# A change to a kernel

A Trainium2 kernel in Tile. Each change is traced through the code before it is run; then its result is given, and at the end why.

## The inputs

From the reference program:

~~~python
kernel_name = 'mk_seq_preln_d2_jaxref_r8_d271b7'
~~~

The reference program's inputs, by name, type and shape:

~~~text
L0_attn_u: float32 [8, 512, 128]
L0_attn_W_in: float32 [128, 128]
L0_attn_W_out: float32 [128, 128]
L0_attn_Wp: float32 [384, 128]
L0_attn_bp: float32 [384]
L0_attn_alpha_log: float32 [128]
L0_attn_delta_bias: float32 [128]
L0_attn_log_gamma: float32 []
L0_ffn_W: float32 [8, 128, 128]
L0_ffn_b: float32 [8, 128]
L0_ffn_logits: float32 [8]
L0_ffn_u: float32 [8]
L1_attn_ln_g: float32 [128]
L1_attn_ln_b: float32 [128]
L1_attn_w_qkvb: float32 [128, 512]
L1_attn_b_qkvb: float32 [512]
L1_attn_w_out: float32 [128, 128]
L1_attn_b_out: float32 [128]
L1_ffn_w_router: float32 [128, 8]
L1_ffn_w1: float32 [8, 128, 512]
L1_ffn_b1: float32 [8, 512]
L1_ffn_w2: float32 [8, 512, 128]
L1_ffn_b2: float32 [8, 128]
~~~

## The kernel

This version passes the check below.

~~~python
from contextlib import ExitStack
import concourse.bass as bass
import concourse.tile as tile
from concourse import mybir
from concourse.masks import make_identity
from concourse._compat import with_exitstack
F32 = mybir.dt.float32
U32 = mybir.dt.uint32
AF = mybir.ActivationFunctionType
ALU = mybir.AluOpType
AX = mybir.AxisListType
P = 128
NH = 16
DH = 8
TC = 64
HALF = TC // 2
BL = 4
NR = 2 * DH
NE = 8
NHB = 4
SQUARINGS = 24
TINY = 1e-30
LN_EPS = 1e-5
NORM_EPS = 1e-6
EPS_A = 1e-4
EPS = 1e-12
@with_exitstack
def seq_kernel(
    ctx: ExitStack,
    tc: tile.TileContext,
    u: bass.AP,
    W_in: bass.AP,
    W_out: bass.AP,
    Wp: bass.AP,
    bp: bass.AP,
    alpha_log: bass.AP,
    delta_bias: bass.AP,
    log_gamma: bass.AP,
    ffn_W: bass.AP,
    ffn_b: bass.AP,
    ffn_logits: bass.AP,
    ffn_u: bass.AP,
    ln_g: bass.AP,
    ln_b: bass.AP,
    w_qkvb: bass.AP,
    b_qkvb: bass.AP,
    w_out: bass.AP,
    b_out: bass.AP,
    w_router: bass.AP,
    w1: bass.AP,
    b1: bass.AP,
    w2: bass.AP,
    b2: bass.AP,
    out: bass.AP,
):
    nc = tc.nc
    B, T, D = u.shape
    NT = B // 2
    NG = T // TC
    N = B * TC
    NB = N // BL
    HN = N // 2
    QB = B // 2
    const = ctx.enter_context(tc.tile_pool(name="const", bufs=1))
    pipe = ctx.enter_context(tc.tile_pool(name="pipe", bufs=1))
    small = ctx.enter_context(tc.tile_pool(name="small", bufs=2))
    scanp = ctx.enter_context(tc.tile_pool(name="scan", bufs=2))
    dram = ctx.enter_context(tc.tile_pool(name="dram", bufs=2, space=bass.MemoryType.DRAM))
    ps_mm = ctx.enter_context(tc.tile_pool(name="ps_mm", bufs=2, space=bass.MemoryType.PSUM))
    ps_st = ctx.enter_context(tc.tile_pool(name="ps_st", bufs=1, space=bass.MemoryType.PSUM))
    ps_h = ctx.enter_context(tc.tile_pool(name="ps_h", bufs=2, space=bass.MemoryType.PSUM))
    ps_o = ctx.enter_context(tc.tile_pool(name="ps_o", bufs=2, space=bass.MemoryType.PSUM))
    def ctile(shape, name, dtype=F32):
        return const.tile(shape, dtype, tag=name, name=name)
    def ptile(shape, tag, bufs=1, dtype=F32):
        return pipe.tile(shape, dtype, tag=tag, name=tag, bufs=bufs)
    def stile(shape, tag, dtype=F32):
        return small.tile(shape, dtype, tag=tag, name=tag)
    def mm_tile():
        return ps_mm.tile([P, N], F32, tag="mm", name="mm")
    def ph_tile():
        return ps_h.tile([P, N], F32, tag="ph", name="ph")
    def po_tile():
        return ps_o.tile([P, N], F32, tag="po", name="po")
    def of_sequence(tile_, g, dram_):
        v = tile_.rearrange("p (h c) d -> p h c d", c=2)
        for b in range(B):
            rows_b = slice(b % QB * HALF, (b % QB + 1) * HALF)
            yield (
                v[rows_b, :, b // QB, :],
                dram_[b, g * TC : (g + 1) * TC, :].rearrange("(h t) d -> t h d", h=2),
            )
    def load_x(g):
        x = ptile([P, NT, D], "x", 2)
        for dst, src in of_sequence(x, g, u):
            nc.sync.dma_start(dst, src)
        return x
    w_both = ptile([P, 2, P], "hid", 2 * NHB)
    nc.sync.dma_start(w_both[:, 0, :], W_in)
    nc.sync.dma_start(w_both[:, 1, :], W_out)
    first_x = load_x(0)
    wp_raw = ptile([P, 3, D], "hid", 2 * NHB)
    nc.sync.dma_start(wp_raw, Wp.rearrange("(c p) d -> p c d", p=P))
    R_BP, R_AL, R_DB, R_G, R_B, R_QKVB, R_B1 = 0, 3, 4, 5, 6, 7, 11
    n_rows = R_B1 + NE * NHB
    rows = ptile([n_rows, P], "hid", 2 * NHB)
    nc.scalar.dma_start(rows[R_BP : R_BP + 3], bp.rearrange("(c p) -> c p", p=P))
    for r, v in ((R_AL, alpha_log), (R_DB, delta_bias), (R_G, ln_g), (R_B, ln_b)):
        nc.scalar.dma_start(rows[r : r + 1], v.rearrange("(c p) -> c p", p=P))
    nc.scalar.dma_start(rows[R_QKVB : R_QKVB + 4], b_qkvb.rearrange("(c p) -> c p", p=P))
    nc.scalar.dma_start(rows[R_B1:], b1.rearrange("e (c p) -> (e c) p", p=P))
    lg_col = ctile([P, 1], "lg_col")
    nc.scalar.dma_start(lg_col, log_gamma.to_broadcast([P, 1]))
    pick = ctile([P, 2, NE], "pick")
    nc.scalar.dma_start(pick[:, 0, :], ffn_logits.partition_broadcast(P))
    nc.scalar.dma_start(pick[:, 1, :], ffn_u.partition_broadcast(P))
    wqkvb = ctile([P, 4 * P], "wqkvb")
    nc.sync.dma_start(wqkvb, w_qkvb)
    wo = ctile([P, P], "wo")
    nc.sync.dma_start(wo, w_out)
    wr = ctile([P, NE], "wr")
    nc.sync.dma_start(wr, w_router)
    b2_sb = ctile([NE, D], "b2_sb")
    nc.sync.dma_start(b2_sb, b2)
    bout_bc = ctile([P, D], "bout_bc")
    nc.sync.dma_start(bout_bc, b_out.partition_broadcast(P))
    w1_sb = ctile([P, NE, NHB * P], "w1_sb")
    w2_sb = ctile([P, NE, NHB, D], "w2_sb")
    for h in range(2):
        e = slice(h * NE // 2, (h + 1) * NE // 2)
        nc.sync.dma_start(w1_sb[:, e], w1[e].rearrange("e d f -> d e f"))
        nc.sync.dma_start(w2_sb[:, e], w2[e].rearrange("e (c p) o -> p e c o", p=P))
    ident = ctile([P, P], "ident")
    make_identity(nc, ident)
    ones = ptile([P, P], "hid", 2 * NHB)
    nc.vector.memset(ones, 1.0)
    mhalf = ctile([P, NT], "mhalf")
    nc.vector.memset(mhalf, -0.5)
    eps_col = ctile([P, 1], "eps_col")
    nc.vector.memset(eps_col, EPS)
    head_ones = ctile([P, P], "head_ones")
    nc.gpsimd.memset(head_ones, 1.0)
    for base_, step in ((0, 1), (DH - 1, -1)):
        nc.gpsimd.affine_select(
            out=head_ones.rearrange("p (h i) -> p h i", i=DH),
            in_=head_ones.rearrange("p (h i) -> p h i", i=DH),
            pattern=[[-DH * step, NH], [0, DH]],
            compare_op=ALU.is_ge,
            fill=0.0,
            base=base_,
            channel_multiplier=step,
        )
    iota8i = ctile([P, NE], "iota8i", U32)
    nc.gpsimd.iota(iota8i, pattern=[[1, NE]], base=0, channel_multiplier=0)
    iota8 = ctile([P, NE], "iota8")
    nc.vector.tensor_copy(iota8, iota8i)
    iotapi = ctile([P, 1], "iotapi", U32)
    nc.gpsimd.iota(iotapi, pattern=[[0, 1]], base=0, channel_multiplier=1)
    iotap = ctile([P, 1], "iotap")
    nc.vector.tensor_copy(iotap, iotapi)
    st = [ps_st.tile([P, N], F32, tag=f"st{i}", name=f"st{i}") for i in range(2)]
    NS = DH * B * (BL + 1)
    def terms(n):
        return st[n % 2][:, 0:NS].rearrange("p (jb s) -> p jb s", s=BL + 1)
    def w_of(n):
        return st[n % 2][:, NS : NS + B * BL].rearrange("p (b t) -> p b t", t=BL)
    u_16 = st[1][:, NS + B * BL : NS + 5 * B * BL].rearrange("p (b t) -> p b t", b=B)
    nc.vector.memset(st[0], 0.0)
    nc.vector.memset(st[1], 0.0)
    t_mats = []
    for i in range(2):
        t_mats.append(ctile([P, NB, BL * BL], f"tmat{i}"))
        nc.gpsimd.memset(t_mats[i], 0.0)
    so = ctile([P, 26 * HN], "so")
    decay = ctile([P, B, TC + 1], "decay")
    nc.vector.memset(decay[:, :, 0:1], 0.0)
    wT = ctile([P, 5, P], "wT")
    pw = mm_tile()
    for c in range(3):
        nc.tensor.transpose(pw[:, c * P : (c + 1) * P], wp_raw[:, c, :], ident)
    nc.tensor.transpose(pw[:, 3 * P : 4 * P], w_both[:, 0, :], ident)
    nc.vector.tensor_copy(wT[:, 0:4, :], pw.rearrange("p (c k) -> p c k", k=P))
    pr = mm_tile()
    nc.tensor.transpose(pr[:, 0:P], w_both[:, 1, :], ident)
    nc.tensor.transpose(pr[:, P : P + n_rows], rows, ident[:n_rows, :n_rows])
    nc.vector.tensor_copy(wT[:, 4, :], pr[:, 0:P])
    cols = ctile([P, n_rows], "cols")
    nc.vector.tensor_copy(cols, pr[:, P : P + n_rows])
    def col(r):
        return cols[:, r : r + 1]
    dbias = ctile([P, 1], "dbias")
    nc.vector.tensor_add(dbias, col(R_BP), col(R_DB))
    nbq = ctile([P, 1], "nbq")
    nc.vector.tensor_scalar_mul(nbq, col(R_QKVB), -1.0)
    def softplus(dst, absx, relux):
        nc.scalar.activation(absx, absx, AF.Exp, scale=-1.0)
        nc.scalar.activation(absx, absx, AF.Ln, bias=1.0)
        nc.gpsimd.tensor_add(dst, absx, relux)
    nalpha = ctile([P, 1], "nalpha")
    sp_a = ctile([P, 2], "sp_a")
    nc.scalar.preload_act_table_set("natural_log_exp_and_others")
    nc.scalar.activation(sp_a[:, 0:1], col(R_AL), AF.Abs)
    nc.vector.tensor_scalar_max(sp_a[:, 1:2], col(R_AL), 0.0)
    softplus(nalpha, sp_a[:, 0:1], sp_a[:, 1:2])
    nc.vector.tensor_scalar_mul(nalpha, nalpha, -1.0)
    pk = ctile([P, 6], "pk")
    sc = ctile([P, NE], "sc")
    ex = ctile([P, NE], "ex")
    nc.vector.tensor_reduce(pk[:, 0:1], pick[:, 0, :], AX.X, ALU.max)
    nc.vector.tensor_scalar_sub(sc, pick[:, 0, :], pk[:, 0:1])
    nc.scalar.activation(ex, sc, AF.Exp)
    nc.vector.tensor_reduce(pk[:, 1:2], ex, AX.X, ALU.add)
    nc.scalar.activation(pk[:, 2:3], pk[:, 1:2], AF.Ln)
    nc.vector.tensor_scalar_sub(sc, sc, pk[:, 2:3])
    nc.scalar.activation(ex, pick[:, 1, :], AF.Ln)
    nc.scalar.activation(ex, ex, AF.Ln, scale=-1.0)
    nc.vector.tensor_sub(sc, sc, ex)
    top = ctile([P, 8], "top")
    topi = ctile([P, 8], "topi", U32)
    nc.vector.max(out=top, in_=sc)
    nc.vector.max_index(out=topi, in_max=top, in_values=sc)
    nc.vector.tensor_copy(pk[:, 3:4], topi[:, 0:1])
    nc.vector.scalar_tensor_tensor(pk[:, 4:5], pk[:, 3:4], float(D), iotap, ALU.mult, ALU.add)
    w_row = ctile([P, 1], "w_row", U32)
    nc.vector.tensor_copy(w_row, pk[:, 4:5])
    b_row = ctile([P, 1], "b_row", U32)
    nc.vector.tensor_copy(b_row, topi[:, 0:1])
    wsel = ctile([P, D], "wsel")
    bsel = ctile([P, D], "bsel")
    for dst, src, row in (
        (wsel, ffn_W.rearrange("e d f -> (e d) f"), w_row),
        (bsel, ffn_b, b_row),
    ):
        nc.gpsimd.indirect_dma_start(
            out=dst[:, :],
            out_offset=None,
            in_=src,
            in_offset=bass.IndirectOffsetOnAxis(ap=row[:, :1], axis=0),
        )
    sp = ctile([P, 24], "sp")
    smax, rmax, tr0, rtr, sums, lam, sig = (sp[:, i : i + 2] for i in (0, 2, 4, 6, 8, 12, 14))
    nc.vector.tensor_reduce(smax, w_both, AX.X, ALU.max, apply_absolute_value=True)
    pm = ph_tile()
    nc.tensor.transpose(pm[0:2, 0:P], smax, ident)
    diag = ctile([2, 4], "diag")
    nc.vector.tensor_reduce(diag[:, 0:1], pm[0:2, 0:P], AX.X, ALU.max)
    nc.vector.tensor_scalar(diag[:, 2:4], ident[0:2, 0:2], diag[:, 0:1], None, ALU.mult)
    pm = ph_tile()
    nc.tensor.matmul(pm[:, 0:2], lhsT=ones[0:2, :], rhs=diag[:, 2:4], start=True, stop=True)
    nc.vector.tensor_scalar_max(smax, pm[:, 0:2], TINY)
    nc.vector.reciprocal(rmax, smax)
    a0 = ptile([P, 2, P], "x3")
    sq_tmp = ptile([P, 2, P], "xne")
    def over_both(v):
        return v.unsqueeze(2).to_broadcast([P, 2, P])
    def trace_of(dst, src, masks):
        nc.vector.tensor_mul(sq_tmp, src, masks)
        part = stile([P, 2], "part")
        nc.vector.tensor_reduce(part, sq_tmp, AX.X, ALU.add)
        pt = ph_tile()
        nc.tensor.matmul(pt[:, 0:2], lhsT=ones, rhs=part, start=True, stop=True)
        nc.vector.tensor_scalar_max(dst, pt[:, 0:2], TINY)
    def squared(src):
        pq = ph_tile()
        for i in range(2):
            nc.tensor.matmul(
                pq[:, i * P : (i + 1) * P], lhsT=src[:, i, :], rhs=src[:, i, :], start=True, stop=True
            )
        return pq[:, 0 : 2 * P].rearrange("p (i k) -> p i k", k=P)
    eye_both = ident.unsqueeze(1).to_broadcast([P, 2, P])
    cur = ptile([P, 2, P], "part", 2)
    nc.vector.tensor_mul(cur, w_both, over_both(rmax))
    for step in range(SQUARINGS + 1):
        sq = squared(cur)
        cur = a0 if step == 0 else ptile([P, 2, P], "part", 2)
        if step % 3 == 0:
            nc.vector.tensor_copy(cur, sq)
            trace_of(tr0 if step == 0 else rtr, cur, eye_both)
            nc.vector.reciprocal(rtr, tr0 if step == 0 else rtr)
            nc.vector.tensor_mul(cur, cur, over_both(rtr))
        else:
            nc.vector.tensor_copy(cur, sq)
    trace_of(sums, cur, a0)
    trace_of(rtr, cur, eye_both)
    nc.vector.reciprocal(rtr, rtr)
    nc.vector.tensor_mul(lam, sums, rtr)
    nc.vector.tensor_mul(lam, lam, tr0)
    half = ctile([P, 2], "half")
    nc.vector.memset(half, 0.5)
    nc.gpsimd.tensor_tensor(sig, lam, half, ALU.pow)
    nc.gpsimd.tensor_mul(sig, sig, smax)
    nc.gpsimd.tensor_scalar_max(sig, sig, 1.0)
    gain = ctile([P, 1], "gain")
    nc.gpsimd.tensor_mul(gain, sig[:, 0:1], sig[:, 1:2])
    nc.vector.reciprocal(gain, gain)
    nc.scalar.activation(lg_col, lg_col, AF.Exp)
    nc.gpsimd.tensor_mul(gain, gain, lg_col)
    def statistics(src, part="b"):
        st = stile([P, NT, 6], "st" + part)
        mv = stile([P, NT, 2], "mv" + part)
        for i in range(NT):
            nc.vector.bn_stats(st[:, i, :], src[:, i, :])
            nc.vector.bn_aggr(mv[:, i, :], st[:, i, :])
        rstd = stile([P, NT], "rstd" + part)
        nc.gpsimd.tensor_scalar_add(rstd, mv[:, :, 1], LN_EPS)
        nc.gpsimd.tensor_tensor(rstd, rstd, mhalf, ALU.pow)
        return mv, rstd
    def normalised(src, mv, rstd, part="b"):
        shift = stile([P, NT], "shift" + part)
        nc.vector.scalar_tensor_tensor(shift, mv[:, :, 0], -1.0, rstd, ALU.mult, ALU.mult)
        xn = ptile([P, NT, D], "xn" + part)
        for i in range(NT):
            nc.scalar.activation(
                xn[:, i, :], src[:, i, :], AF.Identity, bias=shift[:, i : i + 1], scale=rstd[:, i : i + 1]
            )
        return xn
    def transposed(xn, psum=mm_tile):
        pt = psum()
        for i in range(NT):
            nc.tensor.transpose(pt[:, i * P : (i + 1) * P], xn[:, i, :], ident)
        return pt
    def project(weights, xT):
        pt = mm_tile()
        nc.tensor.matmul(pt, lhsT=weights, rhs=xT, start=True, stop=True)
        return pt
    def tokens_out(xT, weights, psum=mm_tile):
        pt = psum()
        for i in range(NT):
            nc.tensor.matmul(
                pt[:, i * P : (i + 1) * P], lhsT=xT[:, i * P : (i + 1) * P], rhs=weights, start=True, stop=True
            )
        return pt.rearrange("p (i d) -> p i d", d=D)
    def over_tiles(v):
        return v.unsqueeze(1).to_broadcast([P, NT, D])
    z_prev = None
    def ssm(x):
        nonlocal z_prev
        mv, rstd = statistics(x)
        xT = ptile([P, N], "xT")
        nc.scalar.copy(xT, transposed(normalised(x, mv, rstd)))
        pd = project(wT[:, 0, :], xT)
        t1 = ptile([P, N], "a1")
        t2 = ptile([P, N], "a2")
        nc.vector.tensor_scalar(t2, pd, dbias, 0.0, ALU.add, ALU.max)
        nc.scalar.preload_act_table_set("natural_log_exp_and_others")
        nc.scalar.activation(t1, pd, AF.Abs, bias=dbias)
        softplus(t1, t1, t2)
        nc.scalar.activation(t1, t1, AF.Exp, scale=nalpha)
        nc.vector.tensor_scalar_min(t1, t1, 1.0 - EPS_A)
        tb = ptile([P, N], "a3")
        nc.scalar.activation(tb, project(wT[:, 1, :], xT), AF.Tanh, bias=col(R_BP + 1))
        tcc = ptile([P, N], "a4")
        nc.scalar.activation(tcc, project(wT[:, 2, :], xT), AF.Tanh, bias=col(R_BP + 2))
        pu = project(wT[:, 3, :], xT)
        a2 = ptile([P, N], "a5")
        nc.scalar.activation(a2, t1, AF.Square)
        r = ptile([P, N], "a6")
        nc.scalar.activation(r, tb, AF.Square)
        p = ptile([P, N], "a7")
        nc.scalar.activation(p, tcc, AF.Square)
        nc.gpsimd.tensor_add(p, p, a2)
        nc.gpsimd.tensor_mul(a2, a2, r)
        d = t2
        nc.vector.tensor_sub(d, p, r)
        nc.vector.tensor_mul(d, d, d)
        nc.vector.scalar_tensor_tensor(d, a2, 4.0, d, ALU.mult, ALU.add)
        nc.scalar.activation(d, d, AF.Ln, bias=eps_col)
        nc.scalar.activation(d, d, AF.Exp, scale=0.5)
        nc.gpsimd.tensor_add(p, p, r)
        nc.vector.tensor_add(p, p, d)
        nc.vector.tensor_scalar(p, p, 0.5, EPS, ALU.mult, ALU.add)
        nc.vector.tensor_scalar_max(p, p, 1.0)
        nc.scalar.activation(p, p, AF.Ln)
        nc.scalar.activation(p, p, AF.Exp, scale=-0.5)
        def by_half(v):
            return v.rearrange("p (h b t) -> p h b t", h=2, b=B)
        def steps_of(v):
            return v.rearrange("p b (h t) -> p h b t", h=2)
        nc.vector.tensor_mul(steps_of(decay[:, :, 1:]), by_half(t1), by_half(p))
        nc.gpsimd.tensor_mul(tb, tb, p)
        nc.gpsimd.tensor_mul(tcc, tcc, p)
        drive = ptile([P, B, TC + 1], "drive")
        nc.vector.tensor_mul(steps_of(drive[:, :, 1:]), by_half(tb), by_half(pu))
        z = ptile([P, B, TC + 1], "z")
        if z_prev is None:
            nc.vector.memset(drive[:, :, 0:1], 0.0)
        else:
            nc.vector.tensor_copy(drive[:, :, 0:1], z_prev[:, :, TC : TC + 1])
        nc.vector.tensor_tensor_scan(
            z.rearrange("p b t -> p (b t)"),
            decay.rearrange("p b t -> p (b t)"),
            drive.rearrange("p b t -> p (b t)"),
            0.0,
            ALU.mult,
            ALU.add,
        )
        z_prev = z
        nc.gpsimd.tensor_mul(by_half(r), by_half(tcc), steps_of(z[:, :, 0:TC]))
        x1 = ptile([P, NT, D], "x1")
        nc.vector.scalar_tensor_tensor(x1, tokens_out(r, wT[:, 4, :]), gain, x, ALU.mult, ALU.add)
        return x1
    def linear(x1):
        mv, rstd = statistics(x1)
        xT = ptile([P, N], "xT")
        nc.vector.tensor_copy(xT, transposed(normalised(x1, mv, rstd)))
        x1b = ptile([P, NT, D], "a3")
        nc.gpsimd.tensor_add(x1b, x1, over_tiles(bsel))
        x2 = ptile([P, NT, D], "x2")
        nc.vector.tensor_add(x2, tokens_out(xT, wsel), x1b)
        return x2
    def by_block(v):
        return v.rearrange("p (k t) -> p k t", t=BL)
    def delta_in(g, x2):
        mv, rstd = statistics(x2)
        rstd2 = stile([P, NT], "rstd2")
        nc.gpsimd.tensor_mul(rstd2, rstd, rstd)
        nc.gpsimd.tensor_mul(rstd2, rstd2, mv[:, :, 1])
        nc.gpsimd.tensor_scalar_add(rstd2, rstd2, LN_EPS)
        nc.gpsimd.tensor_tensor(rstd2, rstd2, mhalf, ALU.pow)
        xin = normalised(x2, mv, rstd)
        xh = ptile([P, NT, D], "x1")
        for i in range(NT):
            nc.scalar.mul(xh[:, i, :], xin[:, i, :], rstd2[:, i : i + 1])
        base = ptile([P, NT, D], "base", 2)
        nc.gpsimd.tensor_add(base, x2, xin)
        nc.gpsimd.tensor_add(base, base, over_tiles(bout_bc))
        nT = ptile([P, N], "a1")
        nc.scalar.activation(nT, transposed(xh), AF.Identity, bias=col(R_B), scale=col(R_G))
        kn = ptile([P, N], "kn")
        n2 = ptile([P, N], "a2")
        pk_ = project(wqkvb[:, P : 2 * P], nT)
        nc.scalar.activation(kn, pk_, AF.Identity, bias=col(R_QKVB + 1))
        nc.scalar.activation(n2, pk_, AF.Square, bias=col(R_QKVB + 1))
        pn = project(head_ones, n2)
        nc.vector.tensor_scalar_max(n2, pn, NORM_EPS * NORM_EPS)
        nc.scalar.activation(n2, n2, AF.Ln)
        nc.scalar.activation(n2, n2, AF.Exp, scale=-0.5)
        nc.gpsimd.tensor_mul(kn, kn, n2)
        qn = ptile([P, N], "qn")
        nc.scalar.activation(qn, project(wqkvb[:, 0:P], nT), AF.Identity, bias=nbq, scale=-1.0)
        beta = ptile([P, N], "beta")
        nc.scalar.activation(beta, project(wqkvb[:, 3 * P : 4 * P], nT), AF.Sigmoid, bias=col(R_QKVB + 3))
        vals = ptile([P, N], "vals", 2)
        nc.scalar.activation(
            vals, project(wqkvb[:, 2 * P : 3 * P], nT), AF.Identity, bias=col(R_QKVB + 2)
        )
        scratch = dram.tile([2, 2, P, HN], F32, tag="scratch", name="scratch")
        for x, src in enumerate((qn, kn)):
            nc.sync.dma_start(
                scratch[x].rearrange("h p c -> p h c"), src.rearrange("p (h c) -> p h c", h=2)
            )
        kb, qb, bb = by_block(kn), by_block(qn), by_block(beta)
        pa, pb, pc, pd = (ptile([P, N], t) for t in ("a3", "a4", "a5", "a6"))
        nc.gpsimd.tensor_mul(pa, qn, kn)
        pb, pc, pd = by_block(pb), by_block(pc), by_block(pd)
        nc.gpsimd.tensor_mul(pd[:, :, 0:3], kb[:, :, 1:4], kb[:, :, 0:3])
        nc.gpsimd.tensor_mul(pd[:, :, 3:4], kb[:, :, 3:4], kb[:, :, 0:1])
        nc.gpsimd.tensor_mul(pc[:, :, 2:4], kb[:, :, 2:4], kb[:, :, 0:2])
        nc.gpsimd.tensor_mul(pc[:, :, 0:2], qb[:, :, 2:4], kb[:, :, 0:2])
        nc.gpsimd.tensor_mul(pb[:, :, 0:3], qb[:, :, 1:4], kb[:, :, 0:3])
        nc.gpsimd.tensor_mul(pb[:, :, 3:4], qb[:, :, 3:4], kb[:, :, 0:1])
        tm = t_mats[g % 2]
        planes = ptile([P, 2 * N + N // 2], "planes", 2)
        flat = lambda v: v.rearrange("p k t -> p (k t)")
        a1 = ptile([P, NB, 4], "a7")
        an = ptile([P, NB, 4], "a1")
        a2, n2_ = an[:, :, 0:2], an[:, :, 2:4]
        ps = by_block(project(head_ones, flat(pd)))
        nc.scalar.copy(a1, ps)
        ps = by_block(project(head_ones, flat(pc)))
        nc.scalar.copy(a2, ps[:, :, 2:4])
        nc.scalar.copy(planes[:, 2 * N :].rearrange("p (k t) -> p k t", t=2), ps[:, :, 0:2])
        nc.scalar.mul(tm[:, :, 0 : BL * BL : BL + 1], bb, -1.0)
        nc.gpsimd.tensor_mul(a1[:, :, 0:3], a1[:, :, 0:3], bb[:, :, 1:4])
        nc.gpsimd.tensor_mul(a1[:, :, 3:4], a1[:, :, 3:4], bb[:, :, 3:4])
        nc.gpsimd.tensor_mul(a2, a2, bb[:, :, 2:4])
        nc.gpsimd.tensor_mul(tm[:, :, 4:15:5], a1[:, :, 0:3], bb[:, :, 0:3])
        nc.gpsimd.tensor_mul(n2_, a1[:, :, 1:3], a1[:, :, 0:2])
        nc.gpsimd.tensor_sub(n2_, a2, n2_)
        nc.gpsimd.tensor_mul(tm[:, :, 8:14:5], n2_, bb[:, :, 0:2])
        nc.gpsimd.tensor_mul(a2[:, :, 1:2], a2[:, :, 1:2], a1[:, :, 0:1])
        nc.gpsimd.tensor_mul(n2_[:, :, 0:1], n2_[:, :, 0:1], a1[:, :, 2:3])
        nc.gpsimd.tensor_sub(a1[:, :, 3:4], a1[:, :, 3:4], a2[:, :, 1:2])
        nc.gpsimd.tensor_sub(a1[:, :, 3:4], a1[:, :, 3:4], n2_[:, :, 0:1])
        nc.gpsimd.tensor_mul(tm[:, :, 12:13], a1[:, :, 3:4], bb[:, :, 0:1])
        nc.scalar.copy(planes[:, 0:N], project(head_ones, pa))
        nc.scalar.copy(planes[:, N : 2 * N], project(head_ones, flat(pb)))
        return scratch, vals, planes, base
    n_block = 0
    def delta_rule(g, scratch, vals, planes):
        nonlocal n_block
        tm = t_mats[g % 2].rearrange("p (h b k) s -> p h b k s", h=2, b=B)
        xo = ptile([P, N], "xo", 2)
        upd = ptile([P, N], "upd")
        for h in range(2):
            cols_h = slice(h * HN, (h + 1) * HN)
            kq = scanp.tile([P, NR * HN], F32, tag="kq", name="kq")
            xq, xk = h, 1 - h
            q0, w0, v0 = ((0, 9, 17), (18, 8, 8))[h]
            for x, src in ((xq, scratch[0, h]), (xk, scratch[1, h])):
                spread = bass.AP(src.tensor, src.offset, [[DH * HN, NH], [0, DH], [1, DH * HN]])
                nc.sync.dma_start(kq[:, x * DH * HN : (x + 1) * DH * HN], spread)
            nc.sync.dma_start(so[:, v0 * HN : (v0 + 1) * HN], vals[:, cols_h])
            kq_v = kq.rearrange("p (x jb t) -> p x jb t", x=2, t=HALF)
            kq_k = kq_v[:, xk].rearrange("p (j b) t -> p j b t", b=B)
            so_0 = so[:, 9 * h * HN : 9 * h * HN + 1]
            so_v = bass.AP(
                so_0.tensor,
                so_0.offset,
                [list(so_0.ap[0]), [9 * HN, 2], [HALF, DH * B], [1, HALF]],
            )
            so_r = so[:, w0 * HN : (w0 + 9) * HN].rearrange("p (r b t) -> p b t r", b=B, t=HALF)
            for k in range(HALF // BL):
                n = n_block
                n_block += 1
                ts = slice(k * BL, (k + 1) * BL)
                sum_n, w = terms(n), w_of(n)
                u4 = u_16[:, :, n % 4 * BL : (n % 4 + 1) * BL]
                state = sum_n[:, :, BL].unsqueeze(1).unsqueeze(3).to_broadcast([P, 2, DH * B, BL])
                nc.vector.tensor_mul(so_v[:, :, :, ts], kq_v[:, :, :, ts], state)
                nc.vector.tensor_reduce(w, so_r[:, :, ts, :], AX.X, ALU.add)
                prod = scanp.tile([P, B, BL, BL], F32, tag="prod", name="prod", bufs=1)
                nc.vector.tensor_mul(
                    prod,
                    tm[:, h, :, k, :].rearrange("p b (t s) -> p b t s", s=BL),
                    w.unsqueeze(2).to_broadcast([P, B, BL, BL]),
                )
                nc.vector.tensor_reduce(u4, prod, AX.X, ALU.add)
                nc.vector.tensor_mul(
                    sum_n[:, :, 0:BL].rearrange("p (j b) t -> p j b t", b=B),
                    kq_k[:, :, :, ts],
                    u4.unsqueeze(1).to_broadcast([P, DH, B, BL]),
                )
                nc.vector.tensor_reduce(terms(n + 1)[:, :, BL], sum_n, AX.X, ALU.add)
                if n % 4 == 3:
                    t4 = slice((k - 3) * BL, (k + 1) * BL)
                    nc.scalar.copy(upd[:, cols_h].rearrange("p (b t) -> p b t", b=B)[:, :, t4], u_16)
            uh = by_block(upd[:, cols_h])
            d0 = by_block(planes[:, cols_h])
            d13 = by_block(planes[:, N:][:, cols_h])
            d2 = planes[:, 2 * N + h * HN // 2 :][:, 0 : HN // 2].rearrange("p (k t) -> p k t", t=2)
            parts = (
                (d0, uh, slice(0, 4)),
                (d13[:, :, 0:3], uh[:, :, 0:3], slice(1, 4)),
                (d2, uh[:, :, 0:2], slice(2, 4)),
                (d13[:, :, 3:4], uh[:, :, 0:1], slice(3, 4)),
            )
            pt = po_tile()
            for j in range(DH):
                nc.tensor.matmul(
                    pt[:, 0:HN],
                    lhsT=wo,
                    rhs=so[:, (q0 + j) * HN : (q0 + j + 1) * HN],
                    start=(j == 0),
                    stop=False,
                )
            for qk, us, t in parts:
                nc.gpsimd.tensor_mul(qk, qk, us)
                nc.tensor.matmul(
                    by_block(pt[:, 0:HN])[:, :, t], lhsT=wo, rhs=qk, start=False, stop=(t.start == 3)
                )
            nc.scalar.copy(xo[:, cols_h], pt[:, 0:HN])
        return xo
    def experts(g, xo, base):
        x3 = ptile([P, NT, D], "x3")
        pt = po_tile()
        for i in range(NT):
            nc.tensor.transpose(pt[:, i * P : (i + 1) * P], xo[:, i * P : (i + 1) * P], ident)
        nc.vector.tensor_add(x3, pt.rearrange("p (i d) -> p i d", d=D), base)
        mv, rstd = statistics(x3, "e")
        x3T = ptile([P, N], "x3T")
        nc.vector.tensor_copy(x3T, transposed(normalised(x3, mv, rstd, "e"), po_tile))
        pl = po_tile()
        for i in range(NT):
            nc.tensor.matmul(
                pl[:, i * NE : (i + 1) * NE], lhsT=x3T[:, i * P : (i + 1) * P], rhs=wr, start=True, stop=True
            )
        pl = pl[:, 0 : NT * NE].rearrange("p (i e) -> p i e", e=NE)
        def over_experts(v):
            return v.unsqueeze(2).to_broadcast([P, NT, NE])
        stat = stile([P, NT], "stat")
        prob = stile([P, NT, NE], "prob")
        nc.vector.tensor_reduce(stat, pl, AX.X, ALU.max)
        nc.vector.tensor_sub(prob, pl, over_experts(stat))
        nc.scalar.activation(prob, prob, AF.Exp)
        nc.vector.tensor_reduce(stat, prob, AX.X, ALU.add)
        nc.vector.reciprocal(stat, stat)
        nc.vector.tensor_mul(prob, prob, over_experts(stat))
        best = stile([P, NT, 8], "best")
        besti = stile([P, NT, 8], "besti", U32)
        for i in range(NT):
            nc.vector.max(out=best[:, i, :], in_=prob[:, i, :])
            nc.vector.max_index(out=besti[:, i, :], in_max=best[:, i, :], in_values=prob[:, i, :])
        nc.vector.tensor_copy(best, besti)
        chosen = stile([P, 2, NT, NE], "chosen")
        for c in range(2):
            nc.vector.tensor_tensor(
                chosen[:, c],
                iota8.unsqueeze(1).to_broadcast([P, NT, NE]),
                over_experts(best[:, :, c]),
                ALU.is_equal,
            )
        nc.vector.tensor_add(chosen[:, 0], chosen[:, 0], chosen[:, 1])
        nc.vector.tensor_mul(prob, prob, chosen[:, 0])
        pt = po_tile()
        for i in range(NT):
            nc.tensor.transpose(pt[0:NE, i * P : (i + 1) * P], prob[:, i, :], ident)
        probT = ptile([NE, N], "xne")
        nc.scalar.copy(probT, pt[0:NE, :])
        acc = ptile([P, NT, D], "acc")
        nc.vector.tensor_add(acc, tokens_out(probT, b2_sb, po_tile), x3)
        def hidden_of(e):
            hidden = []
            for c in range(NHB):
                ph = ph_tile()
                nc.tensor.matmul(ph, lhsT=w1_sb[:, e, c * P : (c + 1) * P], rhs=x3T, start=True, stop=True)
                hid = ptile([P, N], "hid", 2 * NHB)
                nc.scalar.activation(hid, ph, AF.Gelu_apprx_tanh, bias=col(R_B1 + e * NHB + c))
                hidden.append(hid)
            return hidden
        following = hidden_of(0)
        for e in range(NE):
            hidden = following
            if e + 1 < NE:
                following = hidden_of(e + 1)
            po = po_tile().rearrange("p (i d) -> p i d", d=D)
            for i in range(NT):
                for c in range(NHB):
                    nc.tensor.matmul(
                        po[:, i, :],
                        lhsT=hidden[c][:, i * P : (i + 1) * P],
                        rhs=w2_sb[:, e, c, :],
                        start=(c == 0),
                        stop=(c == NHB - 1),
                    )
            part = ptile([P, NT, D], "part", 2)
            nc.vector.tensor_mul(part, po, prob[:, :, e : e + 1].to_broadcast([P, NT, D]))
            nc.gpsimd.tensor_add(acc, acc, part)
        for src, dst in of_sequence(acc, g, out):
            nc.sync.dma_start(dst, src)
    def before(g):
        return delta_in(g, linear(ssm(first_x if g == 0 else load_x(g))))
    ready, done = before(0), None
    for g in range(NG):
        scratch, vals, planes, base = ready
        if g + 1 < NG:
            ready = before(g + 1)
        xo = delta_rule(g, scratch, vals, planes)
        if done is not None:
            experts(*done)
        done = (g, xo, base)
    experts(*done)
_INS = [
    "L0_attn_u",
    "L0_attn_W_in",
    "L0_attn_W_out",
    "L0_attn_Wp",
    "L0_attn_bp",
    "L0_attn_alpha_log",
    "L0_attn_delta_bias",
    "L0_attn_log_gamma",
    "L0_ffn_W",
    "L0_ffn_b",
    "L0_ffn_logits",
    "L0_ffn_u",
    "L1_attn_ln_g",
    "L1_attn_ln_b",
    "L1_attn_w_qkvb",
    "L1_attn_b_qkvb",
    "L1_attn_w_out",
    "L1_attn_b_out",
    "L1_ffn_w_router",
    "L1_ffn_w1",
    "L1_ffn_b1",
    "L1_ffn_w2",
    "L1_ffn_b2",
]
_OUTS = [((8, 512, 128), "float32")]
def kernel(**inputs):
    import numpy as _np
    import concourse.bacc as _bacc
    import concourse.tile as _tile
    from concourse import mybir as _mybir
    from concourse.bass_utils import run_bass_kernel_spmd as _run
    nc = _bacc.Bacc("TRN2", target_bir_lowering=False, num_devices=1)
    arrays, args = {}, []
    for name in _INS:
        a = _np.asarray(inputs[name])
        a = _np.ascontiguousarray(a.reshape(1, 1) if a.ndim == 0 else a)
        arrays[f"in_{name}_dram"] = a
        args.append(nc.dram_tensor(f"in_{name}_dram", a.shape, _mybir.dt.from_np(a.dtype), kind="ExternalInput").ap())
    for i, (shape, dtype) in enumerate(_OUTS):
        dt = _mybir.dt.from_np(_np.dtype(dtype))
        args.append(nc.dram_tensor(f"out_{i}_dram", shape, dt, kind="ExternalOutput").ap())
    with _tile.TileContext(nc) as tc:
        seq_kernel(tc, *args)
    r = _run(nc, [arrays], core_ids=[0])
    got = tuple(r.results[0][f"out_{i}_dram"] for i in range(len(_OUTS)))
    return got[0]
~~~

## The check

Each version is built for the chip and then run in the instruction-level simulator with its race detector on. The run must end, and the outputs must be finite and agree with the reference within bounds. A version can fail by a data race, a semaphore race, a deadlock, NaN or inf, wrong values, a read of memory that it has not written, or a refusal by the build. The simulator fills memory that was never written with NaN and refuses most reads of bytes that still belong to an earlier tile. Tile gives a tile its slot at its first write; tiles of one tag take their slots in the order in which the code first writes them, while other ready work may be reordered; a deadlock over slots is found when the kernel is built. The race detector takes semaphore waits and drains, with what follows from them, as order. Queue order serves between TensorE's matmuls and transposes, except in the row-tile case below; on another engine it does not order a compute instruction's write after an earlier compute instruction's read, whatever the distance. It also counts as data races, when nothing orders them, two engines on one PSUM bank and 32-partition quadrant, reads included; two matmuls from different row tiles of one tiling mode into one bank and quadrant; and two Pool instructions in which different Q7 cores both read or both write the same 16 partitions, the cores being counted from each operand's start partition. A wait on an engine's compute instruction covers its earlier compute instructions. Most reads of SBUF or PSUM bytes last written under another tensor's name are refused, padding included.

## Change 1, to the kernel above

~~~diff
--- before.py
+++ after.py
@@ -6,6 +6,7 @@
 from concourse._compat import with_exitstack
 F32 = mybir.dt.float32
 U32 = mybir.dt.uint32
+I32 = mybir.dt.int32
 AF = mybir.ActivationFunctionType
 ALU = mybir.AluOpType
 AX = mybir.AxisListType
@@ -19,6 +20,7 @@
 NE = 8
 NHB = 4
 SQUARINGS = 24
+GROUPS = (2, 2, 2, 1, 1)
 TINY = 1e-30
 LN_EPS = 1e-5
 NORM_EPS = 1e-6
@@ -60,12 +62,19 @@
     N = B * TC
     NB = N // BL
     HN = N // 2
+    CH = [i for i, n in enumerate(GROUPS) for _ in range(n)]
+    assert len(CH) == NG
+    MAXT = max(GROUPS) * NT
+    def blocks_of(n):
+        return (2 * n * N - NE) // P + NE
+    MAXB = blocks_of(max(GROUPS))
     QB = B // 2
     const = ctx.enter_context(tc.tile_pool(name="const", bufs=1))
     pipe = ctx.enter_context(tc.tile_pool(name="pipe", bufs=1))
     small = ctx.enter_context(tc.tile_pool(name="small", bufs=2))
     scanp = ctx.enter_context(tc.tile_pool(name="scan", bufs=2))
     dram = ctx.enter_context(tc.tile_pool(name="dram", bufs=2, space=bass.MemoryType.DRAM))
+    tables = ctx.enter_context(tc.tile_pool(name="tables", bufs=1, space=bass.MemoryType.DRAM))
     ps_mm = ctx.enter_context(tc.tile_pool(name="ps_mm", bufs=2, space=bass.MemoryType.PSUM))
     ps_st = ctx.enter_context(tc.tile_pool(name="ps_st", bufs=1, space=bass.MemoryType.PSUM))
     ps_h = ctx.enter_context(tc.tile_pool(name="ps_h", bufs=2, space=bass.MemoryType.PSUM))
@@ -76,6 +85,8 @@
         return pipe.tile(shape, dtype, tag=tag, name=tag, bufs=bufs)
     def stile(shape, tag, dtype=F32):
         return small.tile(shape, dtype, tag=tag, name=tag)
+    def gtile(shape, tag, dtype=F32):
+        return small.tile(shape, dtype, tag=tag, name=tag, bufs=1)
     def mm_tile():
         return ps_mm.tile([P, N], F32, tag="mm", name="mm")
     def ph_tile():
@@ -91,19 +102,19 @@
                 dram_[b, g * TC : (g + 1) * TC, :].rearrange("(h t) d -> t h d", h=2),
             )
     def load_x(g):
-        x = ptile([P, NT, D], "x", 2)
+        x = ptile([P, NT, D], "x")
         for dst, src in of_sequence(x, g, u):
             nc.sync.dma_start(dst, src)
         return x
-    w_both = ptile([P, 2, P], "hid", 2 * NHB)
+    w_both = ptile([P, 2, P], "hid", 3)
     nc.sync.dma_start(w_both[:, 0, :], W_in)
     nc.sync.dma_start(w_both[:, 1, :], W_out)
     first_x = load_x(0)
-    wp_raw = ptile([P, 3, D], "hid", 2 * NHB)
+    wp_raw = ptile([P, 3, D], "hid", 3)
     nc.sync.dma_start(wp_raw, Wp.rearrange("(c p) d -> p c d", p=P))
     R_BP, R_AL, R_DB, R_G, R_B, R_QKVB, R_B1 = 0, 3, 4, 5, 6, 7, 11
     n_rows = R_B1 + NE * NHB
-    rows = ptile([n_rows, P], "hid", 2 * NHB)
+    rows = ptile([n_rows, P], "hid", 3)
     nc.scalar.dma_start(rows[R_BP : R_BP + 3], bp.rearrange("(c p) -> c p", p=P))
     for r, v in ((R_AL, alpha_log), (R_DB, delta_bias), (R_G, ln_g), (R_B, ln_b)):
         nc.scalar.dma_start(rows[r : r + 1], v.rearrange("(c p) -> c p", p=P))
@@ -124,15 +135,13 @@
     nc.sync.dma_start(b2_sb, b2)
     bout_bc = ctile([P, D], "bout_bc")
     nc.sync.dma_start(bout_bc, b_out.partition_broadcast(P))
-    w1_sb = ctile([P, NE, NHB * P], "w1_sb")
     w2_sb = ctile([P, NE, NHB, D], "w2_sb")
     for h in range(2):
         e = slice(h * NE // 2, (h + 1) * NE // 2)
-        nc.sync.dma_start(w1_sb[:, e], w1[e].rearrange("e d f -> d e f"))
         nc.sync.dma_start(w2_sb[:, e], w2[e].rearrange("e (c p) o -> p e c o", p=P))
     ident = ctile([P, P], "ident")
     make_identity(nc, ident)
-    ones = ptile([P, P], "hid", 2 * NHB)
+    ones = ctile([P, P], "ones")
     nc.vector.memset(ones, 1.0)
     mhalf = ctile([P, NT], "mhalf")
     nc.vector.memset(mhalf, -0.5)
@@ -154,6 +163,26 @@
     nc.gpsimd.iota(iota8i, pattern=[[1, NE]], base=0, channel_multiplier=0)
     iota8 = ctile([P, NE], "iota8")
     nc.vector.tensor_copy(iota8, iota8i)
+    before_ones = ctile([P, P], "before_ones")
+    nc.gpsimd.memset(before_ones, 1.0)
+    nc.gpsimd.affine_select(
+        out=before_ones,
+        in_=before_ones,
+        pattern=[[1, P]],
+        compare_op=ALU.is_gt,
+        fill=0.0,
+        base=0,
+        channel_multiplier=-1,
+    )
+    iotabi = ctile([P, MAXB + 1], "iotabi", U32)
+    nc.gpsimd.iota(iotabi, pattern=[[1, MAXB + 1]], base=0, channel_multiplier=0)
+    iotab = ctile([P, MAXB + 1], "iotab")
+    nc.vector.tensor_copy(iotab, iotabi)
+    thresholds = ctile([P, MAXT], "thresholds")
+    nc.vector.tensor_scalar_mul(thresholds, iotab[:, 0:MAXT], float(P))
+    follows = ctile([P, NE, MAXT], "follows")
+    nc.vector.memset(follows, 1.0)
+    nc.vector.memset(follows[:, :, 0:1], 0.0)
     iotapi = ctile([P, 1], "iotapi", U32)
     nc.gpsimd.iota(iotapi, pattern=[[0, 1]], base=0, channel_multiplier=1)
     iotap = ctile([P, 1], "iotap")
@@ -188,6 +217,13 @@
     nc.vector.tensor_copy(cols, pr[:, P : P + n_rows])
     def col(r):
         return cols[:, r : r + 1]
+    FW = NHB * P + NHB
+    w1b_dram = tables.tile([NE * P, FW], F32, tag="w1b_dram", name="w1b_dram")
+    nc.sync.dma_start(w1b_dram[:, 0 : NHB * P], w1.rearrange("e d f -> (e d) f"))
+    nc.sync.dma_start(
+        w1b_dram[:, NHB * P :].rearrange("(e p) c -> p e c", p=P),
+        cols[:, R_B1:].rearrange("p (e c) -> p e c", c=NHB),
+    )
     dbias = ctile([P, 1], "dbias")
     nc.vector.tensor_add(dbias, col(R_BP), col(R_DB))
     nbq = ctile([P, 1], "nbq")
@@ -250,7 +286,7 @@
     nc.vector.tensor_scalar_max(smax, pm[:, 0:2], TINY)
     nc.vector.reciprocal(rmax, smax)
     a0 = ptile([P, 2, P], "x3")
-    sq_tmp = ptile([P, 2, P], "xne")
+    sq_tmp = ptile([P, 2, P], "yb")
     def over_both(v):
         return v.unsqueeze(2).to_broadcast([P, 2, P])
     def trace_of(dst, src, masks):
@@ -268,11 +304,11 @@
             )
         return pq[:, 0 : 2 * P].rearrange("p (i k) -> p i k", k=P)
     eye_both = ident.unsqueeze(1).to_broadcast([P, 2, P])
-    cur = ptile([P, 2, P], "part", 2)
+    cur = ptile([P, 2, P], "xbT", 2)
     nc.vector.tensor_mul(cur, w_both, over_both(rmax))
     for step in range(SQUARINGS + 1):
         sq = squared(cur)
-        cur = a0 if step == 0 else ptile([P, 2, P], "part", 2)
+        cur = a0 if step == 0 else ptile([P, 2, P], "xbT", 2)
         if step % 3 == 0:
             nc.vector.tensor_copy(cur, sq)
             trace_of(tr0 if step == 0 else rtr, cur, eye_both)
@@ -305,10 +341,10 @@
         nc.gpsimd.tensor_scalar_add(rstd, mv[:, :, 1], LN_EPS)
         nc.gpsimd.tensor_tensor(rstd, rstd, mhalf, ALU.pow)
         return mv, rstd
-    def normalised(src, mv, rstd, part="b"):
+    def normalised(src, mv, rstd, part="b", bufs=1):
         shift = stile([P, NT], "shift" + part)
         nc.vector.scalar_tensor_tensor(shift, mv[:, :, 0], -1.0, rstd, ALU.mult, ALU.mult)
-        xn = ptile([P, NT, D], "xn" + part)
+        xn = ptile([P, NT, D], "xn" + part, bufs)
         for i in range(NT):
             nc.scalar.activation(
                 xn[:, i, :], src[:, i, :], AF.Identity, bias=shift[:, i : i + 1], scale=rstd[:, i : i + 1]
@@ -440,7 +476,7 @@
         nc.scalar.activation(qn, project(wqkvb[:, 0:P], nT), AF.Identity, bias=nbq, scale=-1.0)
         beta = ptile([P, N], "beta")
         nc.scalar.activation(beta, project(wqkvb[:, 3 * P : 4 * P], nT), AF.Sigmoid, bias=col(R_QKVB + 3))
-        vals = ptile([P, N], "vals", 2)
+        vals = ptile([P, N], "vals")
         nc.scalar.activation(
             vals, project(wqkvb[:, 2 * P : 3 * P], nT), AF.Identity, bias=col(R_QKVB + 2)
         )
@@ -561,15 +597,16 @@
                 )
             nc.scalar.copy(xo[:, cols_h], pt[:, 0:HN])
         return xo
-    def experts(g, xo, base):
+    def route(g, xo, base, group):
         x3 = ptile([P, NT, D], "x3")
         pt = po_tile()
         for i in range(NT):
             nc.tensor.transpose(pt[:, i * P : (i + 1) * P], xo[:, i * P : (i + 1) * P], ident)
         nc.vector.tensor_add(x3, pt.rearrange("p (i d) -> p i d", d=D), base)
         mv, rstd = statistics(x3, "e")
+        x3n = normalised(x3, mv, rstd, "e", 3)
         x3T = ptile([P, N], "x3T")
-        nc.vector.tensor_copy(x3T, transposed(normalised(x3, mv, rstd, "e"), po_tile))
+        nc.vector.tensor_copy(x3T, transposed(x3n, po_tile))
         pl = po_tile()
         for i in range(NT):
             nc.tensor.matmul(
@@ -586,60 +623,199 @@
         nc.vector.tensor_reduce(stat, prob, AX.X, ALU.add)
         nc.vector.reciprocal(stat, stat)
         nc.vector.tensor_mul(prob, prob, over_experts(stat))
-        best = stile([P, NT, 8], "best")
+        best = small.tile([P, NT, 8], F32, tag="best", name="best", bufs=4)
         besti = stile([P, NT, 8], "besti", U32)
+        bestf = stile([P, NT, 8], "bestf")
         for i in range(NT):
             nc.vector.max(out=best[:, i, :], in_=prob[:, i, :])
             nc.vector.max_index(out=besti[:, i, :], in_max=best[:, i, :], in_values=prob[:, i, :])
-        nc.vector.tensor_copy(best, besti)
-        chosen = stile([P, 2, NT, NE], "chosen")
+        nc.vector.tensor_copy(bestf, besti)
+        both = stile([P, NT, NE], "both")
+        tiles = slice(len(group["chunks"]) * NT, (len(group["chunks"]) + 1) * NT)
         for c in range(2):
             nc.vector.tensor_tensor(
-                chosen[:, c],
+                group["chosen"][:, c, tiles, :],
                 iota8.unsqueeze(1).to_broadcast([P, NT, NE]),
-                over_experts(best[:, :, c]),
+                over_experts(bestf[:, :, c]),
                 ALU.is_equal,
             )
-        nc.vector.tensor_add(chosen[:, 0], chosen[:, 0], chosen[:, 1])
-        nc.vector.tensor_mul(prob, prob, chosen[:, 0])
+        nc.vector.tensor_add(
+            group["taken"][:, :, tiles].rearrange("p e i -> p i e"),
+            group["chosen"][:, 0, tiles, :],
+            group["chosen"][:, 1, tiles, :],
+        )
+        nc.vector.tensor_mul(
+            both, prob, group["taken"][:, :, tiles].rearrange("p e i -> p i e")
+        )
         pt = po_tile()
         for i in range(NT):
-            nc.tensor.transpose(pt[0:NE, i * P : (i + 1) * P], prob[:, i, :], ident)
-        probT = ptile([NE, N], "xne")
+            nc.tensor.transpose(pt[0:NE, i * P : (i + 1) * P], both[:, i, :], ident)
+        probT = ptile([NE, N], "xT")
         nc.scalar.copy(probT, pt[0:NE, :])
-        acc = ptile([P, NT, D], "acc")
+        acc = ptile([P, NT, D], "acc", 3)
         nc.vector.tensor_add(acc, tokens_out(probT, b2_sb, po_tile), x3)
-        def hidden_of(e):
-            hidden = []
-            for c in range(NHB):
+        group["chunks"].append((g, x3n, best, acc))
+    n_done = []
+    places = [
+        tables.tile([MAXB * P, D], F32, tag=f"places{i}", name=f"places{i}") for i in range(2)
+    ]
+    zeros = ptile([P, D], "yb")
+    nc.vector.memset(zeros, 0.0)
+    for table in places:
+        nc.sync.dma_start(
+            table.rearrange("(j p) d -> p j d", p=P), zeros.unsqueeze(1).to_broadcast([P, MAXB, D])
+        )
+    def new_group(n):
+        nt = n * NT
+        return {
+            "n": n,
+            "chunks": [],
+            "chosen": stile([P, 2, MAXT, NE], "chosen")[:, :, 0:nt, :],
+            "taken": stile([P, NE * MAXT], "taken")[:, 0 : NE * nt].rearrange("p (e i) -> p e i", e=NE),
+        }
+    def experts(group):
+        n = group["n"]
+        nt, nblk = n * NT, blocks_of(n)
+        chosen, taken = group["chosen"], group["taken"].rearrange("p e i -> p (e i)")
+        pr = po_tile()
+        earlier, totals = pr[:, 0 : NE * nt], pr[:, NE * nt : 2 * NE * nt]
+        nc.tensor.matmul(totals, lhsT=ones, rhs=taken, start=True, stop=True)
+        nc.tensor.matmul(earlier, lhsT=before_ones, rhs=taken, start=True, stop=True)
+        if nt == MAXT:
+            mask = follows.rearrange("p e i -> p (e i)")
+        else:
+            mask = gtile([P, NE * nt], "mask")
+            nc.vector.tensor_copy(mask.rearrange("p (e i) -> p e i", e=NE), follows[:, :, 0:nt])
+        runf = gtile([P, NE * MAXT], "runf")[:, 0 : NE * nt]
+        nc.vector.tensor_tensor_scan(runf, mask, totals, 0.0, ALU.mult, ALU.add)
+        run = runf.rearrange("p (e i) -> p e i", e=NE)
+        full = gtile([P, NE, MAXT], "full")[:, :, 0:nt]
+        nc.vector.tensor_tensor(
+            full,
+            run[:, :, nt - 1 : nt].to_broadcast([P, NE, nt]),
+            thresholds[:, 0:nt].unsqueeze(1).to_broadcast([P, NE, nt]),
+            ALU.is_gt,
+        )
+        nblks = gtile([P, NE], "nblks")
+        nc.vector.tensor_reduce(nblks, full, AX.X, ALU.add)
+        ends = gtile([P, NE], "ends")
+        nc.vector.tensor_tensor_scan(ends, ones[:, 0:NE], nblks, 0.0, ALU.mult, ALU.add)
+        place = gtile([P, NE * MAXT], "place")[:, 0 : NE * nt]
+        nc.vector.tensor_sub(place, runf, totals)
+        nc.vector.tensor_add(place, place, earlier)
+        starts = gtile([P, NE], "starts")
+        nc.vector.tensor_sub(starts, ends, nblks)
+        place = place.rearrange("p (e i) -> p e i", e=NE)
+        nc.vector.scalar_tensor_tensor(
+            place, starts.unsqueeze(2).to_broadcast([P, NE, nt]), float(P), place, ALU.mult, ALU.add
+        )
+        nc.vector.tensor_mul(
+            chosen, chosen, place.rearrange("p e i -> p i e").unsqueeze(1).to_broadcast([P, 2, nt, NE])
+        )
+        destf = gtile([P, 2, MAXT], "destf")[:, :, 0:nt]
+        nc.vector.tensor_reduce(destf, chosen, AX.X, ALU.add)
+        dest = stile([P, 2, MAXT], "dest", U32)
+        nc.vector.tensor_copy(dest[:, :, 0:nt], destf)
+        of_block = gtile([1, MAXB, NE], "of_block")[:, 0:nblk]
+        nc.vector.tensor_tensor(
+            of_block,
+            ends[0:1].unsqueeze(1).to_broadcast([1, nblk, NE]),
+            iotab[0:1, 0:nblk].unsqueeze(2).to_broadcast([1, nblk, NE]),
+            ALU.is_le,
+        )
+        expert = gtile([1, MAXB], "expert")[:, 0:nblk]
+        nc.vector.tensor_reduce(expert, of_block, AX.X, ALU.add)
+        where = stile([1, 2, MAXB], "where", I32)[:, :, 0:nblk]
+        for i, size in enumerate((NHB * P, P)):
+            nc.vector.tensor_scalar(where[:, i], expert, NE - 1.0, float(size), ALU.min, ALU.mult)
+        table = places[len(n_done) % 2]
+        n_done.append(n)
+        results = dram.tile([MAXB * P, D], F32, tag="results", name="results")
+        for k, (_, x3n, _, _) in enumerate(group["chunks"]):
+            for c in range(2):
+                for i in range(NT):
+                    nc.gpsimd.indirect_dma_start(
+                        out=table[0 : nblk * P, :],
+                        out_offset=bass.IndirectOffsetOnAxis(
+                            ap=dest[:, c, k * NT + i : k * NT + i + 1], axis=0
+                        ),
+                        in_=x3n[:, i, :],
+                        in_offset=None,
+                    )
+        w2_f = w2_sb.rearrange("p e c o -> p (e c o)")
+        for j0 in range(0, nblk, 4):
+            m = min(4, nblk - j0)
+            rows_j = slice(j0 * P, (j0 + m) * P)
+            xb = ptile([P, 4, D], "xb", 2)[:, 0:m]
+            nc.sync.dma_start(xb, table[rows_j].rearrange("(j p) d -> p j d", p=P))
+            pt = po_tile()
+            for j in range(m):
+                nc.tensor.transpose(pt[:, j * P : (j + 1) * P], xb[:, j, :], ident)
+            xbT = ptile([P, N], "xbT", 2)[:, 0 : m * P]
+            nc.vector.tensor_copy(xbT, pt[:, 0 : m * P])
+            po = po_tile()
+            for j in range(m):
+                at = nc.tensor.value_load(
+                    where[:, 0, j0 + j : j0 + j + 1], min_val=0, max_val=(NE - 1) * NHB * P
+                )
+                row_at = nc.sync.value_load(
+                    where[:, 1, j0 + j : j0 + j + 1], min_val=0, max_val=(NE - 1) * P
+                )
+                w1b = ptile([P, FW], "w1b", 4)
+                nc.sync.dma_start(w1b, w1b_dram[bass.ds(row_at, P), :])
                 ph = ph_tile()
-                nc.tensor.matmul(ph, lhsT=w1_sb[:, e, c * P : (c + 1) * P], rhs=x3T, start=True, stop=True)
-                hid = ptile([P, N], "hid", 2 * NHB)
-                nc.scalar.activation(hid, ph, AF.Gelu_apprx_tanh, bias=col(R_B1 + e * NHB + c))
-                hidden.append(hid)
-            return hidden
-        following = hidden_of(0)
-        for e in range(NE):
-            hidden = following
-            if e + 1 < NE:
-                following = hidden_of(e + 1)
-            po = po_tile().rearrange("p (i d) -> p i d", d=D)
-            for i in range(NT):
+                hid = ptile([P, N], "hid", 3)
+                for c in range(NHB):
+                    cs = slice(c * P, (c + 1) * P)
+                    nc.tensor.matmul(
+                        ph[:, cs],
+                        lhsT=w1b[:, cs],
+                        rhs=xbT[:, j * P : (j + 1) * P],
+                        start=True,
+                        stop=True,
+                    )
+                    nc.scalar.activation(
+                        hid[:, cs], ph[:, cs], AF.Gelu_apprx_tanh, bias=w1b[:, NHB * P + c : NHB * P + c + 1]
+                    )
                 for c in range(NHB):
                     nc.tensor.matmul(
-                        po[:, i, :],
-                        lhsT=hidden[c][:, i * P : (i + 1) * P],
-                        rhs=w2_sb[:, e, c, :],
+                        po[:, j * P : (j + 1) * P],
+                        lhsT=hid[:, c * P : (c + 1) * P],
+                        rhs=w2_f[:, bass.ds(at + c * P, P)],
                         start=(c == 0),
                         stop=(c == NHB - 1),
                     )
-            part = ptile([P, NT, D], "part", 2)
-            nc.vector.tensor_mul(part, po, prob[:, :, e : e + 1].to_broadcast([P, NT, D]))
-            nc.gpsimd.tensor_add(acc, acc, part)
-        for src, dst in of_sequence(acc, g, out):
-            nc.sync.dma_start(dst, src)
+            yb = ptile([P, 4, D], "yb")[:, 0:m]
+            nc.vector.tensor_copy(yb, po[:, 0 : m * P].rearrange("p (j d) -> p j d", d=D))
+            nc.sync.dma_start(results[rows_j].rearrange("(j p) d -> p j d", p=P), yb)
+        for k, (g, _, best, acc) in enumerate(group["chunks"]):
+            for c in range(2):
+                back = ptile([P, NT, D], "back")
+                for i in range(NT):
+                    nc.gpsimd.indirect_dma_start(
+                        out=back[:, i, :],
+                        out_offset=None,
+                        in_=results[0 : nblk * P, :],
+                        in_offset=bass.IndirectOffsetOnAxis(
+                            ap=dest[:, c, k * NT + i : k * NT + i + 1], axis=0
+                        ),
+                    )
+                for i in range(NT):
+                    nc.vector.scalar_tensor_tensor(
+                        acc[:, i, :], back[:, i, :], best[:, i, c : c + 1], acc[:, i, :], ALU.mult, ALU.add
+                    )
+            for src, dst in of_sequence(acc, g, out):
+                nc.sync.dma_start(dst, src)
     def before(g):
         return delta_in(g, linear(ssm(first_x if g == 0 else load_x(g))))
+    group = new_group(GROUPS[0])
+    def after(g, xo, base):
+        nonlocal group
+        route(g, xo, base, group)
+        if len(group["chunks"]) == group["n"]:
+            experts(group)
+            if g + 1 < NG:
+                group = new_group(GROUPS[CH[g + 1]])
     ready, done = before(0), None
     for g in range(NG):
         scratch, vals, planes, base = ready
@@ -647,9 +823,9 @@
             ready = before(g + 1)
         xo = delta_rule(g, scratch, vals, planes)
         if done is not None:
-            experts(*done)
+            after(*done)
         done = (g, xo, base)
-    experts(*done)
+    after(*done)
 _INS = [
     "L0_attn_u",
     "L0_attn_W_in",
~~~

### Trace

1. Hunks in order.
   - `I32`, `GROUPS`, `CH`, `MAXT`, `blocks_of`, `MAXB`: new sizes.
   - `tables`: DRAM pool. `gtile`: one-slot small tiles.
   - `x` goes from 2 slots to 1, `vals` 2 to 1, `hid` 8 to 3. `w1_sb` is removed. `ones` moves to `const`.
   - `before_ones`, `iotab`, `thresholds` and `follows` are added. `w1b_dram` is filled from `w1` and `cols`.
   - `sq_tmp` takes tag `yb`, and `cur` takes `xbT`. `xne` gets 3 slots, `acc` 3, `best` 4. `probT` takes tag `xT`.
   - `route` records the top two per token. `experts` sorts tokens into 128-row blocks, scatters, runs an expert per block with register offsets, and gathers.
   - `after` drives the groups.

2. Sizes. B=8 and TC=64 give N=512, NT=4, NG=8. `CH` is [0,0,1,1,2,2,3,4], length 8. `blocks_of(2)` = 2040//128+8 = 23 and `blocks_of(1)` = 1016//128+8 = 15. The sum of ceil(c/128) over 8 experts is at most (S+1016)/128 = (S-8)/128+8, so no block is missing.

3. SBUF space. An estimate of the old total is about 211,900 bytes against about 208 KiB, so the change is added up.
   - Removed: w1_sb 16384, x 2048, vals 2048, hid 10240, part 4096, which is 34816.
   - Added const: 512+512+96+96+32+256 = 1504.
   - Added pipe: yb 2048, xbT 4096, xne 4096, acc 4096, back 2048, xb 4096, w1b 4·2064 = 8256, which is 28736.
   - Added small: best 256, bestf 256, both 256, chosen 512, taken 512, one-slot tiles 1884, dest 128, where 368, which is 4172.
   - Added total 34412, so the net is -404. Rounding to 32 bytes adds under 100. It fits where the old one fitted.

4. Does one slot of `vals` deadlock? `ready = before(g + 1)` writes vals(g+1) before `delta_rule(g, ...)` reads vals(g) in the code. The write must be held until `nc.sync.dma_start(so[:, v0 * HN ...], vals[:, cols_h])` for h=1. `delta_rule(g)` takes kq, prod, upd, xo and po, and reads scratch(g), planes(g) and tm(g%2). None is produced by `before(g+1)`, and none needs an `mm` slot, which a stalled projection could hold. planes(g+1) takes the second slot, freed by delta_rule(g-1). The wait therefore runs one way. `base` with 2 slots already waits forward like this: base(2) needs base(0) freed by the third stage at g=1, later in the code. No cycle.

5. Does `probT` on tag `xT` close a cycle? Order on xT: ssm(g+1), linear(g+1), probT(g-1), ssm(g+2). linear(g+1) comes before base(g+1), the tile that waits for route(g-1), and nothing after that point in `before(g+1)` needs xT. route(g-1) takes only po PSUM. The chain goes forward.

6. Other slots. acc(3) needs acc(0), released by experts of group 0, which is called before route(2). xne likewise, after the scatters; `best` has 4. `x` is released by `x1` of the same chunk. The three start-up tiles on `hid` finish with wT, cols, smax and the first `cur`. `cur` alternates over two xbT slots as it did over part. x3 is a0 until `trace_of(sums, cur, a0)`.

7. Ranks. affine_select keeps 1 where -p+j > 0, so lhsT[k,m]=1 for k<m and `earlier` counts lower partitions. `totals` is the tile count on every partition. The scan mask is 0 at i=0, so state restarts per expert. place = run - totals + earlier + 128·starts. For n=1 the mask is copied from `follows[:, :, 0:nt]`, 32 wide. Both matmuls use start=True in one bank. The second clears only bits, and `totals` is complete by then. Each DVE operation here has at most one PSUM input, as the Trainium skill's PSUM page requires.

8. Block counts. `full` compares an expert's total with 0,128,...,128(nt-1). A token picks an expert once, so the total is at most 128·nt and ceil is exact. Block j belongs to the count of ends ≤ j. Unused blocks give 8, clamped to 7. Offsets are at most 3584 for w2, and 3584+384+128 = 4096, the row's end. For w1b_dram 896+128 = 1024. Both are in bounds.

9. Are all bytes read written? Both `places` tables are zeroed over 23·128 rows, so padding rows are zero or finite stale rows. `results[rows_j]` covers j0=0,4,...,20 with m=3 last (15 blocks: j0=12, m=3), so all nblk·128 rows are stored before the gather. dest and where are read only over written columns. w1b_dram has columns 0:512 from w1 and 512:516 from `cols[:, R_B1:]`, 32 columns in (e c) order, matching the bias slice. `ones` is written before `diag`.

10. Scatter order. The Trainium skill's DMA page says repeated indices within one scatter lose data and that queue order does not order DMAs. Destinations are unique by step 7. The table is one tile tracked by Tile, so scatters, `xb` loads and reuse two groups later get semaphore waits. The two choices of a token go to distinct experts.

11. PSUM in blocks. `ph[:, cs]` is read by ScalarE while the next matmul targets the same bank. This is one tensor, and Tile serialises two engines on a bank. The hidden layer's four column groups are single matmuls. `po` groups run start to stop one after another in disjoint columns, so clearing bits harms none. pt and po use the two po slots, pt being released by the copy to xbT.

12. Values. `best` now keeps the top-two probabilities and `bestf` the indices. `acc` starts as both·b2 + x3 and adds prob·y, the old sum without its zero terms. w2_f at e·512 + c·128 matches [e,c,o].

13. Registers. value_load runs 23 times on PE and on SP. How many registers a hoisting schedule would hold is not visible in the printed lines.

14. Weighing. No printed fault remains. The riskiest new access is the scatter and reload of `table` through runtime indices, closed by the zero fill and by Tile's dependencies over `table[0 : nblk * P, :]`. Remaining doubt is in the builder's handling of register operands and the thin space margin. The forecast is a pass.

Verdict before the run: it passes the check (chance of passing: 77 in 100).

### Result

The version passed the check.

## Why change 1 passed

A near version produced NaN or inf:

~~~text
NonfiniteError: table_2072 has 13440 nan elements, 20.5078125%
~~~

From that version to this one:

~~~diff
--- before.py
+++ after.py
@@ -656,4 +656,14 @@
         nc.vector.tensor_add(acc, tokens_out(probT, b2_sb, po_tile), x3)
         group["chunks"].append((g, x3n, best, acc))
+    n_done = []
+    places = [
+        tables.tile([MAXB * P, D], F32, tag=f"places{i}", name=f"places{i}") for i in range(2)
+    ]
+    zeros = ptile([P, D], "yb")
+    nc.vector.memset(zeros, 0.0)
+    for table in places:
+        nc.sync.dma_start(
+            table.rearrange("(j p) d -> p j d", p=P), zeros.unsqueeze(1).to_broadcast([P, MAXB, D])
+        )
     def new_group(n):
         nt = n * NT
@@ -719,5 +729,6 @@
         for i, size in enumerate((NHB * P, P)):
             nc.vector.tensor_scalar(where[:, i], expert, NE - 1.0, float(size), ALU.min, ALU.mult)
-        table = dram.tile([MAXB * P, D], F32, tag="table", name="table")
+        table = places[len(n_done) % 2]
+        n_done.append(n)
         results = dram.tile([MAXB * P, D], F32, tag="results", name="results")
         for k, (_, x3n, _, _) in enumerate(group["chunks"]):
@@ -725,5 +736,5 @@
                 for i in range(NT):
                     nc.gpsimd.indirect_dma_start(
-                        out=table[:, :],
+                        out=table[0 : nblk * P, :],
                         out_offset=bass.IndirectOffsetOnAxis(
                             ap=dest[:, c, k * NT + i : k * NT + i + 1], axis=0
@@ -785,5 +796,5 @@
                         out=back[:, i, :],
                         out_offset=None,
-                        in_=results[:, :],
+                        in_=results[0 : nblk * P, :],
                         in_offset=bass.IndirectOffsetOnAxis(
                             ap=dest[:, c, k * NT + i : k * NT + i + 1], axis=0
~~~

The weak place is the padding of the 128-row blocks. The scatters write only the rows that `dest` names, at most 2048 in a two-chunk group. The reload `nc.sync.dma_start(xb, table[rows_j]...)` takes every row of `nblk` = 23 blocks, 2944 rows.

The near version took a fresh `dram.tile(... tag="table" ...)` for each group, and no line wrote its padding. The simulator fills unwritten memory with NaN. The message counts 13440 NaN elements at 20.5078125%, so 65536 elements in all. That is 512 rows of 128, the shape of one four-block `xb` load, with 105 rows never scattered to. The load is the likely reader; the message names only `table_2072`.

This version creates two lasting tiles, `places`, in `tables`. It writes all 23 blocks of each from `zeros.unsqueeze(1).to_broadcast([P, MAXB, D])` before any group, and picks one with `places[len(n_done) % 2]`. A reused table is still the same tensor, so padding holds zeros or an earlier group's finite rows. No token's `dest` points at padding, so those results are never gathered. The diff also narrows the scatter and gather to `0 : nblk * P`. For a one-chunk group the old `results[:, :]` spanned rows that no store had written, but the message does not report that range. The deciding rule, NaN in unwritten memory, comes from the check's description and agrees with the message.

The trace in hindsight. The forecast was right. Step 9 decided it: both `places` tables are zeroed over 23·128 rows, so padding is "zero or finite stale rows", exactly what the near version lacked. Steps 2, 7 and 8 support it with block counts 23 and 15, unique destinations and offsets ending at 4096 and 1024. Step 13 is loose: `value_load` runs 23 times on each of the two engines only in a two-chunk group, and 3·23 + 2·15 = 99 times on each over the whole kernel. The added and removed bytes in step 3 recount to 34412 and 34816, net -404. Its old total "about 211,900" was an estimate not worked out on the page. Step 13 rested on register handling that the printed lines do not show. The pass settles the space, slot and register doubts for this build, and nothing about a chip, which was not run.

To carry over. When rows are scattered by runtime index into a padded table and reloaded as whole blocks, check that every padding row is written first, and that reuse keeps the same tile so earlier contents remain valid to read.
